# A change to a kernel

A Trainium2 kernel in raw Bass. Each change is traced through the code before it is run; then its result is given, and at the end why.

## The inputs

From the reference program:

~~~python
kernel_name = 'mk_xattn_seq_d2_seqx_r8_70f1e6'
~~~

The reference program's inputs, by name, type and shape:

~~~text
x: float32 [32, 64, 256]
ctx_2048: float32 [32, 64, 256]
mask_BxS2_ik0: int32 [32, 64]
L0_xattn_q_w: float32 [256, 256]
L0_xattn_q_b: float32 [256]
L0_xattn_kv_w: float32 [256, 512]
L0_xattn_kv_b: float32 [512]
L0_xattn_out_w: float32 [256, 256]
L0_xattn_out_b: float32 [256]
L0_xattn_postnorm_w: float32 [256]
L0_xattn_mlp_w1: float32 [256, 1024]
L0_xattn_mlp_b1: float32 [1024]
L0_xattn_mlp_w2: float32 [1024, 256]
L0_xattn_mlp_b2: float32 [256]
L1_xattn_gamma: float32 [64]
L1_xattn_beta: float32 [64]
L1_xattn_Wq: float32 [512, 64]
L1_xattn_bq: float32 [512]
L1_xattn_Wkv: float32 [1024, 64]
L1_xattn_bkv: float32 [1024]
L1_xattn_Wo: float32 [64, 512]
L1_xattn_bo: float32 [64]
~~~

## The kernel

This version passes the check below. Parts that the changes do not touch are left out, as marked.

~~~python
from contextlib import ExitStack
import concourse.bass as bass
from concourse import mybir
F32 = mybir.dt.float32
F32R = mybir.dt.float32r
BF16 = mybir.dt.bfloat16
I32 = mybir.dt.int32
ALU = mybir.AluOpType
ACT = mybir.ActivationFunctionType
AX = mybir.AxisListType
NB = 32
GB = 4
NG = NB // GB
T = NB * 8
# ... lines 15 to 28 stand in the diff
UA = (76, 300)
# ... lines 30 to 36 stand in the diff
SMW = 815
class Plan:
    def __init__(self):
        self.steps, self.made = [], set()
        self.idle, self.place = [(b, None) for b in range(7)], {}
        self.before, self.emptied = {}, {}
        self.keep = 0
# ... lines 44 to 51 stand in the diff
        self.emptied[use] = by
        self.idle.append((self.place[use], by))
def plan():
    pl = Plan()
    step, take, give = pl.step, pl.take, pl.give
    steady = [False]
    def pause(k):
        for _ in range(SP[k] if steady[0] else 1):
            yield
    def room(k):
        while len(pl.idle) < k + pl.keep:
            yield "wait"
    def evac(name, *use):
        step(name, *use[1:])
        give(*use)
# ... lines 67 to 118 left out
        for _ in late or ():
            pass
    def layer0_mlp(g):
# ... lines 122 to 144 left out
        for c in range(6):
# ... lines 146 to 149 left out
            if c >= 2:
                yield from pause(18)
            if c < 4:
                step("gs", g, c)
                yield from pause(19)
# ... lines 155 to 207 stand in the diff
        if k >= HEAD[0] and na < 2 or k >= HEAD[3] and na < HEAD[5]:
            na += 1
            next(a, None)
    for _ in layer0_mlp(0):
        if nb == L1AT:
            for what in ("M", "WS", "uu"):
                take(what)
# ... lines 215 to 217 left out
        while na < HEAD[2] * nb / HEAD[1]:
            na += 1
            next(a, None)
    for _ in prep(0):
        if na < HEAD[2] + HEAD[6]:
            na += 1
# ... lines 224 to 230 stand in the diff
            evac("E", "S", u)
# ... lines 232 to 237 stand in the diff
        elif u % 2:
            step("P", u)
            if u % 8 == 7:
                step("fin", u // 8)
    lags = (0, LX, LE, LN, LT, LU, LV)
    steady[0], pl.keep = True, RES
    turn = {j: 8 * GB * (j - 1) + SH[j - 1] for j in range(1, NG)}
    work = {"att": [a, 0, CHA * HEAD[4] / 100, 0, 7 * turn[1]]}
    pos = [0]
    for at in range(7 * T + 1):
        t_ = at // 7
        j = t_ // (8 * GB) + 1
        pos.append(pos[-1] + (1 if j < NG and turn[j] <= t_ < 8 * GB * (j - 1) + CUT else WA))
    def run(key, at):
        w = work.get(key)
        if w is not None:
            a, b = w[3], w[4]
            part = (pos[at + 1] - pos[a]) / (pos[b] - pos[a]) if key == "att" else (at - a + 1) / (b - a)
            while w[1] < w[2] * part:
                if next(w[0], None) == "wait":
                    break
                w[1] += 1
    def complete(key):
        w = work.pop(key, None)
        if w is None:
            return
        pl.keep = 0
        for k, v in enumerate(w[0]):
            assert k < 500
            if v == "wait":
# ... lines 268 to 273 stand in the diff
        for j in range(1, NG):
            if t_ == turn[j]:
                complete("att")
                work["mlp"] = [layer0_mlp(j), 0, CH0, 7 * t_, 7 * (8 * GB * (j - 1) + CUT)]
                if j + 1 < NG:
                    work["att"] = [layer0_att(j + 1), 0, CHA, 7 * t_, 7 * turn[j + 1]]
        for i, k in enumerate(ORD):
            if 0 <= t_ - lags[k] < T:
                stage(k, t_ - lags[k])
# ... lines 283 to 289 stand in the diff
            complete("prep")
    return pl
class Waits:
    def __init__(self, engine):
        self.engine, self.had = engine, {}
    def wait_ge(self, sem, value):
        if value > self.had.get(sem.name, 0):
            self.had[sem.name] = value
            self.engine.wait_ge(sem, value)
def build(nc, hT, xn_d, ctx_d, msk_d, qw_d, kvw_d, ow_d, w1_d, w2_d, l1_d, sm_d, out_d):
    with ExitStack() as es:
        def sb(name, shape, dt=F32):
            return es.enter_context(nc.sbuf_tensor(name, shape, dt))
        def sem(name):
            return es.enter_context(nc.semaphore(name))
        bank = [es.enter_context(nc.psum_tensor(f"bank{i}", [128, 512], F32)) for i in range(8)]
# ... lines 306 to 309 left out
            return small[:, a:a + n]
        wq = [sb(f"wq{i}", [128, 2, 256], F32R) for i in range(2)]
        wk = [sb(f"wk{i}", [128, 2, 256], F32R) for i in range(2)]
        wv = [sb(f"wv{i}", [128, 2, 256], F32R) for i in range(2)]
# ... lines 314 to 322 stand in the diff
        mrow = [sb(f"mrow{i}", [128, GB, 64], BF16) for i in range(2)]
        onesb = sb("onesb", [128, 128], BF16)
        hraw = sb("hraw", [128, 2, GB, 128])
        hh = [sb(f"hh{i}", [128, 2, GB, 128], F32R) for i in range(2)]
        xnat = sb("xnat", [128, 2, 256])
        xo = sb("xo", [128, 2, 256])
        kT = sb("kT", [128, 2, GB, 128])
# ... lines 330 to 339 left out
        AO = sb("AO", [128, 2, GB, 64])
        aos = [sb(f"aos{i}", [128, 2, GB, 64], F32R) for i in range(2)]
        yy = sb("yy", [128, 2, 256])
        ss = sb("ss", [128, 2])
        rr = sb("rr", [128, 2])
        ynT = [sb(f"ynT{i}", [128, 2, 256], F32R) for i in range(2)]
# ... lines 346 to 354 stand in the diff
        dd = sb("dd", [128, 1])
        ee = sb("ee", [128, 1])
        rstd = sb("rstd", [128, 1])
        aa = sb("aa", [128, 1])
        mb = sb("mb", [128, 1])
# ... lines 360 to 367 stand in the diff
        E1 = [E1b[:, i] for i in range(4)]
# ... lines 369 to 376 stand in the diff
        stage = VWb[:, :, :, :].rearrange("p a b c -> p (a b c)").rearrange("p (k n) -> p k n", k=8)
        l1w = E1b[0:64, :, :, :].rearrange("p w a n -> p w (a n)")
        y1 = [sb(f"y1{i}", [128, 256]) for i in range(2)]
        def f(ap):
            return ap.bitcast(F32)
        pl = plan()
        place, steps = pl.place, pl.steps
        d_sm, d_q, d_k, d_v, d_o, d_w1, d_w2, d_l1, d_mk, d_h, d_x, d_c = (
            sem(n) for n in ("d_sm", "d_q", "d_k", "d_v", "d_o", "d_w1", "d_w2", "d_l1", "d_mk", "d_h", "d_x", "d_c"))
        d_out = [sem("d_out0"), sem("d_out1")]
        pool_init, dve_init, dve_own = sem("pool_init"), sem("dve_init"), sem("dve_own")
        pe_steps, dve_steps, act_steps, pool_steps = (
            sem(n) for n in ("pe_steps", "dve_steps", "act_steps", "pool_steps"))
        def on_pool(g, m):
            return g > 0 or m == 0
# ... lines 392 to 406 stand in the diff
            return pe_steps, in_pe[step]
        def act(*step):
            return act_steps, in_act[step]
        def dve(*step):
            return dve_steps, in_dve[step]
        def pool(*step):
            return pool_steps, in_pool[step]
        def qd_of(g, b, m):
            return pool("qd", g, b, m) if on_pool(g, m) else dve("qd", g, b, m)
        def sn_of(g, b, m):
            return pool("sn", g, b, m) if on_pool(g, m) else dve("sn", g, b, m)
        def done(step):
# ... lines 419 to 424 stand in the diff
            i = GB * g + b - k
            return (i // GB, i % GB) if i >= 0 else None
        block = es.enter_context(nc.Block())
        @block.sync
        def _(e):
            w = Waits(e)
            def load_h(g):
                e.dma_start(hraw[:, :, :, :], hT[g].rearrange("p (k b t) -> p k b t", k=2, b=GB)).then_inc(d_h, 16)
            def load_mask(g):
                e.dma_start(mski[:, :, :], msk_d[:, g * GB:(g + 1) * GB, :]).then_inc(d_mk, 16)
            def load_x(g):
# ... lines 436 to 443 stand in the diff
            e.dma_start(stk[:, 1, :, :], kvw_d[1].rearrange("(k p) n -> p k n", p=128)).then_inc(d_v, 16)
            e.dma_start(small[:, :], sm_d).then_inc(d_sm, 16)
            load_mask(0)
            load_x(0)
            load_ctx(0)
            e.dma_start(sto[:, :, :], ow_d.rearrange("(k p) n -> p k n", p=128)).then_inc(d_o, 16)
            e.dma_start(stw1[:, :, :], w1_d.rearrange("(k p) n -> p k n", p=128)).then_inc(d_w1, 16)
            e.dma_start(stage[:, :, :], w2_d.rearrange("(k p) n -> p k n", p=128)).then_inc(d_w2, 16)
            e.dma_start(l1w[:, :, :], l1_d.rearrange("w o n -> o w n")).then_inc(d_l1, 16)
            for name, *key in steps:
                if name == "h" and key[0] + 1 < NG:
                    g = key[0]
                    w.wait_ge(*dve("h", g))
                    load_h(g + 1)
                    load_mask(g + 1)
                elif name == "load" and key[0] < NG:
# ... lines 460 to 466 stand in the diff
                    w.wait_ge(*dve("fin", *key))
                    e.dma_start(out_d[2 * p:2 * p + 2].rearrange("b c s -> (b c) s"), y1[p % 2][:, :]).then_inc(
                        d_out[p % 2], 16)
            w.wait_ge(d_out[0], 16 * (NB // 4))
            w.wait_ge(d_out[1], 16 * (NB // 4))
        @block.tensor
        def _(e):
            w = Waits(e)
            def mm(out, lhsT, rhs, start, stop):
                return e.matmul(out, lhsT, rhs, start=start, stop=stop, skip_group_check=True)
# ... lines 477 to 480 left out
            def take(*use):
                if pl.before[use]:
                    w.wait_ge(*done(pl.before[use]))
                return bank[place[use]]
            def both(b, col, n, lhsT, rhs, start, stop):
                for a in range(0, 128, 64):
                    t = mm(b[a:a + 64, col:col + n], lhsT, rhs, start, stop)
                return t
            W = l1w[:, :, :].rearrange("o w (h c) -> o w h c", h=8)
            for name, *key in steps:
                if name == "obt":
                    pb = take("obt")
                    vb = sm("vb")
                    w.wait_ge(d_o, 16)
                    w.wait_ge(d_sm, 16)
                    mm(pb[:, 0:256], vb[:, 0:1].to_broadcast([128, 128]), sto[:, 0, :], True, False)
                    mm(pb[:, 0:256], vb[:, 1:2].to_broadcast([128, 128]), sto[:, 1, :], False, True).then_inc(pe_steps, 1)
                elif name == "M":
                    pb = take("M")
                    w.wait_ge(d_l1, 16)
                    for h in range(8):
                        t = both(pb, h * 64, 64, W[:, 0, h, :], W[:, 1, h, :], h == 0, h == 7)
                    t.then_inc(pe_steps, 1)
                elif name == "WS":
                    pb = take("WS")
                    for h in range(8):
                        t = both(pb, h * 64, 64, W[:, 2, h, :], W[:, 3, h, :], h == 0, h == 7)
                    t.then_inc(pe_steps, 1)
                elif name == "uu":
                    pb = take("uu")
# ... lines 511 to 517 stand in the diff
                elif name == "K":
                    g, m = key
                    pb = take("K", g, m)
                    w.wait_ge(dve_init, 2)
# ... lines 522 to 526 left out
                    t.then_inc(pe_steps, 1)
                elif name == "Q":
# ... lines 529 to 536 left out
                    t.then_inc(pe_steps, 1)
# ... lines 538 to 599 left out
                elif name == "W1":
# ... lines 601 to 610 left out
                    t.then_inc(pe_steps, 1)
                elif name == "W2":
# ... lines 613 to 615 left out
                    w.wait_ge(*pool("gs", g, d))
                    w.wait_ge(*dve("w2", 3))
# ... lines 618 to 622 left out
                    t.then_inc(pe_steps, 1)
                elif name == "avg":
                    p, = key
                    pb = take("avg", p)
                    w.wait_ge(d_sm, 16)
                    w.wait_ge(*dve("bn", p))
                    mm(pb[:, 0:1], sm("avg"), mv[:, 0:1], True, True).then_inc(pe_steps, 1)
                elif name == "var":
                    p, = key
                    pb = bank[place["avg", p]]
# ... lines 633 to 668 stand in the diff
                    r = u % 4
                    pb = take("T", u)
                    w.wait_ge(*pool("N", u))
# ... lines 672 to 675 left out
                    t.then_inc(pe_steps, 1)
                elif name == "P" and key[0] % 2:
                    u, = key
                    n, s = u // 8, (u // 8) % 2
                    for j in range(2):
                        w.wait_ge(*free("vw", n, j))
                        for tt in (u - 1, u):
                            h, c = tt % 8, 64 * (tt % 2)
                            w.wait_ge(*free("T", tt))
# ... lines 685 to 691 stand in the diff
            w = Waits(e)
            mine = [0]
            def own(instruction):
                mine[0] += 1
                instruction.then_inc(dve_own, 1)
                return mine[0]
            def split(hi, lo, src):
                t = own(e.tensor_copy(hi, src))
                w.wait_ge(dve_own, t)
                return e.tensor_tensor(lo, src, f(hi), ALU.subtract)
            w.wait_ge(d_h, 16)
            split(hh[0][:, :, :, :], hh[1][:, :, :, :], hraw[:, :, :, :]).then_inc(dve_init, 1)
            w.wait_ge(d_k, 16)
            split(wk[0][:, :, :], wk[1][:, :, :], stk[:, 0, :, :]).then_inc(dve_init, 1)
            w.wait_ge(d_q, 16)
            split(wq[0][:, :, :], wq[1][:, :, :], stq[:, :, :]).then_inc(dve_init, 1)
            w.wait_ge(d_v, 16)
            split(wv[0][:, :, :], wv[1][:, :, :], stk[:, 1, :, :]).then_inc(dve_init, 1)
            for name, *key in steps:
                if name == "h":
                    g, = key
                    if g:
                        w.wait_ge(d_h, 16 * (g + 1))
# ... lines 715 to 751 left out
                elif name == "sn":
# ... lines 753 to 756 left out
                    if not on_pool(g, m):
                        w.wait_ge(dve_own, own(t))
                        t = e.tensor_tensor(E0[r][:, c, :], E0[r][:, c, :],
                                            rs0[r][:, c].unsqueeze(2).to_broadcast([128, 4, 128]), ALU.mult)
                    t.then_inc(dve_steps, 1)
                elif name == "o1":
# ... lines 763 to 765 left out
                    w.wait_ge(*act("o0", g, b))
                    e.scalar_tensor_tensor(AO[:, :, b, :], o[:, :, 1, :], sm("par")[:, 1:2], tmpo[r][:, :, :],
                                           ALU.mult, ALU.add).then_inc(dve_steps, 1)
                elif name == "obt":
                    w.wait_ge(d_o, 16)
                    split(wo[0][:, :, :], wo[1][:, :, :], sto[:, :, :])
                    bk = place["obt",]
                    w.wait_ge(*pe("obt"))
                    e.tensor_tensor(obt[:, :], bank[bk][:, 0:256], sm("ob"), ALU.add).then_inc(dve_steps, 1)
                elif name == "w1":
                    z = slice(256 * key[0], 256 * key[0] + 256)
                    w.wait_ge(*pool("pw"))
                    split(w1[0][:, :, z], w1[1][:, :, z], stw1[:, :, z]).then_inc(dve_steps, 1)
                elif name == "w2":
                    z = slice(2 * key[0], 2 * key[0] + 2)
                    w.wait_ge(d_w2, 16)
                    split(w2[0][:, z, :], w2[1][:, z, :], stage[:, z, :]).then_inc(dve_steps, 1)
# ... lines 783 to 803 stand in the diff
                    w.wait_ge(*free("o", g, GB - 1))
                    if g:
                        w.wait_ge(*pe("O", g - 1))
                    split(aos[0][:, :, :, :], aos[1][:, :, :, :], AO[:, :, :, :]).then_inc(dve_steps, 1)
                elif name == "yy":
# ... lines 809 to 811 left out
                    w.wait_ge(*pool("xo", g))
                    t = own(e.tensor_tensor(yy[:, :, :], bank[bk][:, :].rearrange("p (u n) -> p u n", u=2),
                                            xo[:, :, :], ALU.add))
                    w.wait_ge(dve_own, t)
# ... lines 816 to 818 left out
                    w.wait_ge(dve_own, t)
                    e.tensor_scalar(rr[:, :], ss[:, :], 1e-6, None, ALU.add).then_inc(dve_steps, 1)
                elif name == "yn":
                    g, = key
                    w.wait_ge(*pool("yy", g))
                    for u in range(2):
                        t = e.tensor_scalar(yy[:, u, :], yy[:, u, :], rr[:, u:u + 1], None, ALU.mult)
                    t.then_inc(dve_steps, 1)
                elif name == "ye":
# ... lines 828 to 830 left out
                    e.tensor_tensor(ynT[1][:, :, :], bank[bk][:, :].rearrange("p (k t) -> p k t", k=2),
                                    f(ynT[0][:, :, :]), ALU.subtract).then_inc(dve_steps, 1)
                elif name == "W1e":
# ... lines 834 to 836 left out
                    if g:
                        w.wait_ge(*pool("gs", g - 1, 3))
                    e.tensor_tensor(hm[:, 2 * c:2 * c + 2, :], bank[bk][:, :].rearrange("p (i t) -> p i t", i=2),
                                    sm("b1")[:, 2 * c:2 * c + 2].unsqueeze(2).to_broadcast([128, 2, 256]),
                                    ALU.add).then_inc(dve_steps, 1)
                elif name == "gs":
                    g, c = key
                    z = slice(2 * (c % 2), 2 * (c % 2) + 2)
                    w.wait_ge(*act("gelu", g))
# ... lines 846 to 849 left out
                    e.tensor_copy(gs[0][:, z, :], hm[:, 2 * c:2 * c + 2, :]).then_inc(dve_steps, 1)
                elif name == "X1":
                    g, = key
                    bk = place["W2", g, 0]
                    w.wait_ge(*pe("W2", g, 3))
                    w.wait_ge(*pool("xo", g))
                    for u in range(2):
# ... lines 857 to 868 stand in the diff
                    t = own(e.bn_stats(st6[:, :], X1[p % 4][:, :]))
                    w.wait_ge(dve_own, t)
                    e.bn_aggr(mv[:, :], st6[:, :]).then_inc(dve_steps, 1)
                elif name == "dd":
# ... lines 873 to 875 left out
                    w.wait_ge(dve_own, t)
                    t = own(e.tensor_tensor(dd[:, :], mv[:, 0:1], mu[:, :], ALU.subtract))
                    w.wait_ge(dve_own, t)
                    e.scalar_tensor_tensor(ee[:, :], dd[:, :], dd[:, 0:1], mv[:, 1:2], ALU.mult,
                                           ALU.add).then_inc(dve_steps, 1)
                elif name == "rstd":
# ... lines 882 to 884 left out
                    e.tensor_scalar(rstd[:, :], bank[bk][:, 2:3], 1e-5, None, ALU.add).then_inc(dve_steps, 1)
                elif name == "xn":
                    p, = key
                    w.wait_ge(*pool("rstd", p))
                    t = own(e.tensor_tensor(aa[:, :], rstd[:, :], sm("gamma"), ALU.mult))
                    w.wait_ge(dve_own, t)
                    t = own(e.tensor_tensor(mb[:, :], mu[:, :], aa[:, :], ALU.mult))
# ... lines 892 to 927 stand in the diff
                    u, = key
                    w.wait_ge(*free("S", u))
                    e.reciprocal(rs1[u % 4][:, :], sum1[u % 4][:, :]).then_inc(dve_steps, 1)
                elif name == "U" and not on_act(key[0]):
# ... lines 932 to 940 stand in the diff
                    o = OB[:, s * 256:(s + 1) * 256]
                    z = 64 - a
                    w.wait_ge(*pv(8 * n + 7))
                    if p >= 2:
                        w.wait_ge(d_out[p % 2], 16 * (p // 2))
                    t = own(e.scalar_tensor_tensor(y1[p % 2][a:a + 64, :], o[a:a + 64, :], cbias[a:a + 64, 0:1],
                                                   X1[p % 4][a:a + 64, :], ALU.add, ALU.add))
                    w.wait_ge(dve_own, t)
                    e.tensor_tensor(y1[p % 2][a:a + 64, :], o[z:z + 64, :], y1[p % 2][a:a + 64, :],
                                    ALU.add).then_inc(dve_steps, 1)
        @block.scalar
        def _(e):
            w = Waits(e)
            for name, *key in steps:
                if name == "Ke":
# ... lines 956 to 958 left out
                    w.wait_ge(d_sm, 16)
                    if g:
                        w.wait_ge(*pe("s", g - 1, GB - 1, 1))
                    e.activation(kT[:, m, :, :], bank[bk][:, :].rearrange("p (b t) -> p b t", b=GB), ACT.Identity,
                                 bias=sm("kb")[:, m:m + 1], scale=1.0).then_inc(act_steps, 1)
# ... lines 964 to 970 left out
                elif name == "sexp":
# ... lines 972 to 976 left out
                    for j in range(4):
                        jj = 4 * m + j
                        t = e.activation(E0[r][:, jj, :], bank[bk][:, j * 128:(j + 1) * 128], ACT.Exp,
                                         bias=nm0[r][:, jj:jj + 1], scale=1.0, accum_out=sum0[r][:, jj:jj + 1])
                    t.then_inc(act_steps, 1)
                elif name == "te":
# ... lines 983 to 987 left out
                    e.copy(PT0[:, 4 * m:4 * m + 4, :], bank[bk][:, :].rearrange("p (j t) -> p j t", j=4)).then_inc(act_steps, 1)
                elif name == "o0":
# ... lines 990 to 992 left out
                    if back(g, b, 2):
                        w.wait_ge(*free("o", *back(g, b, 2)))
                    e.activation(tmpo[b % 2][:, :, :], o[:, :, 0, :], ACT.Copy, bias=0.0,
                                 scale=sm("par")[:, 0:1]).then_inc(act_steps, 1)
                elif name == "ye":
# ... lines 998 to 1000 left out
                        w.wait_ge(*pe("W1", g - 1, 3))
                    e.copy(ynT[0][:, :, :], bank[place["y", g]][:, :].rearrange("p (k t) -> p k t", k=2)).then_inc(act_steps, 1)
                elif name == "gelu":
# ... lines 1004 to 1036 stand in the diff
                    w.wait_ge(*dve("X", u))
                    if u >= 4:
                        w.wait_ge(*pe("T", u - 4))
                    for i in range(2):
                        t = e.activation(E1[r][:, i, :], bank[bk][:, i * 256:(i + 1) * 256], ACT.Exp,
                                         bias=nm1[r][:, i:i + 1], scale=1.0, accum_out=sum1[r][:, i:i + 1])
                    t.then_inc(act_steps, 1)
                elif name == "U" and on_act(key[0]):
# ... lines 1045 to 1053 stand in the diff
            e.memset(onesb[:, :], 1.0)
            e.memset(mrow[0][:, :, :], 0.0)
            e.memset(mrow[1][:, :, :], 0.0).then_inc(pool_init, 1)
            for name, *key in steps:
                if name == "pw":
                    w.wait_ge(d_w1, 16)
                    w.wait_ge(d_sm, 16)
# ... lines 1061 to 1063 left out
                    t.then_inc(pool_steps, 1)
                elif name == "qd" and on_pool(key[0], key[2]):
                    g, b, m = key
                    w.wait_ge(*free("Q", g))
                    if back(g, b, 2):
                        w.wait_ge(*pe("s", *back(g, b, 2), 1))
                    e.tensor_tensor(QD[b % 2][:, m, :, :], qT[:, m, b, :].unsqueeze(1).to_broadcast([128, 8, 64]),
                                    sm("hm").unsqueeze(2).to_broadcast([128, 8, 64]), ALU.mult).then_inc(pool_steps, 1)
                elif name == "sn" and on_pool(key[0], key[2]):
                    g, b, m = key
                    r, c = b % 2, slice(4 * m, 4 * m + 4)
                    w.wait_ge(*dve("sn", g, b, m))
                    e.tensor_tensor(E0[r][:, c, :], E0[r][:, c, :],
                                    rs0[r][:, c].unsqueeze(2).to_broadcast([128, 4, 128]), ALU.mult).then_inc(pool_steps, 1)
                elif name == "xo":
                    g, = key
                    w.wait_ge(d_x, 16 * (g + 1))
                    w.wait_ge(*free("obt"))
                    if g:
                        w.wait_ge(*dve("yy", g - 1))
                    e.tensor_tensor(xo[:, :, :], xnat[:, :, :], obt[:, :].unsqueeze(1).to_broadcast([128, 2, 256]),
                                    ALU.add)
                    e.tensor_tensor(xnat[:, :, :], xnat[:, :, :], sm("b2").unsqueeze(1).to_broadcast([128, 2, 256]),
                                    ALU.add).then_inc(pool_steps, 1)
                elif name == "yy":
                    g, = key
                    w.wait_ge(*dve("yy", g))
                    e.tensor_tensor(rr[:, :], rr[:, :], sm("mh"), ALU.pow).then_inc(pool_steps, 1)
                elif name == "gs":
                    g, c = key
# ... lines 1094 to 1104 stand in the diff
                    w.wait_ge(*free("avg", p))
                    e.tensor_tensor(rstd[:, :], rstd[:, :], sm("mh")[:, 0:1], ALU.pow).then_inc(pool_steps, 1)
                elif name == "N":
                    u, = key
                    w.wait_ge(*dve("N", u))
                    e.tensor_tensor(E1[u % 4][:, :, :], E1[u % 4][:, :, :],
                                    rs1[u % 4][:, :].unsqueeze(2).to_broadcast([128, 2, 256]), ALU.mult).then_inc(pool_steps, 1)
def kernel(x, ctx_2048, mask_BxS2_ik0, L0_xattn_q_w, L0_xattn_q_b, L0_xattn_kv_w, L0_xattn_kv_b, L0_xattn_out_w,
# ... lines 1113 to 1120 left out
    ctx = np.asarray(ctx_2048)
# ... lines 1122 to 1167 left out
~~~

## The check

Each version is built for the chip and then run in the instruction-level simulator with its race detector on. The run must end, and the outputs must be finite and agree with the reference within bounds. A version can fail by a data race, a semaphore race, a deadlock, NaN or inf, wrong values, a read of memory that it has not written, or a refusal by the build. The simulator fills memory that was never written with NaN and refuses most reads of bytes that still belong to an earlier tile.

## Change 1, to the kernel above

~~~diff
--- before.py
+++ after.py
@@ -15,14 +15,14 @@
 NEG = -1.0e30
 OFF, OFF0 = 8, 5
 CUT = 24
-ORD = (2, 1, 4, 3, 0, 5, 6)
+ORD = (2, 1, 4, 3, 0, 6, 5)
 MIC = (0, 2, 5, 6, 7, 8, 8, 9, 10, 13, 16, 17, 19, 21, 23, 24, 24)
 CHA = 68
 LX = 1
 PRI = (0, 1, 2)
 L1AT = 2
 EV = (1, 1, 0, 1, 0, 0, 0, 1)
-RES = 1
+RES = 2
 WA = 1.3
 LATE = 2
 HEAD = (20, 25, 25, 42, 42, 5, 13)
@@ -30,7 +30,7 @@
 SH = (6, 1, 0, 4, 2, 6, 10)
 MIC0 = (0, 1, 3, 4, 5, 6, 7, 7, 8, 10, 11, 12, 13, 14, 15, 16, 17)
 SP = (2, 1, 1, 0, 2, 1, 1, 1, 1, 2, 1, 1, 2, 1, 2, 0, 3, 2, 1, 4, 2, 0, 0, 1, 2, 1, 0, 2, 2, 1, 2, 2, 2, 1, 1, 1, 1, 5)
-CH0, CH1, LE, LN, LT, LU, LV = (96, 27, 2, 3, 5, 6, 7)
+CH0, CH1, LE, LN, LT, LU, LV = (96, (15, 3), 2, 3, 5, 6, 8)
 SM = dict(qb=(0, 2), kb=(2, 2), vb=(4, 2), b1=(6, 8), pw=(14, 2), gamma=(16, 1), beta=(17, 1),
           bo=(18, 1), bq=(19, 8), bv=(27, 8), par=(35, 2), hm=(37, 8), ob=(45, 256), b2=(301, 256),
           ident=(557, 128), avg=(685, 128), mh=(813, 2))
@@ -44,8 +44,9 @@
     def step(self, name, *key):
         self.steps.append((name, *key))
         self.made.add((name, *key))
-    def take(self, name, *key):
-        self.place[(name, *key)], self.before[(name, *key)] = self.idle.pop(0)
+    def take(self, name, *key, banks=None):
+        for use in banks or [(name, *key)]:
+            self.place[use], self.before[use] = self.idle.pop(0)
         self.step(name, *key)
     def give(self, *use, by=None):
         by = by or self.steps[-1]
@@ -155,53 +156,40 @@
         yield from pause(20)
         step("X1", g)
         give("W2", g, 0)
-        step("C", g)
-        yield from pause(21)
         step("load", g + 1)
         yield from pause(22)
-    normed = set()
     def norm_pair(p):
-        normed.add(p)
         step("bn", p)
-        yield from pause(23)
+        yield
         yield from room(1)
         take("avg", p)
-        yield from pause(24)
+        yield
         step("dd", p)
-        yield from pause(25)
+        yield
         step("var", p)
-        yield from pause(26)
+        yield
         evac("rstd", "avg", p)
-        yield from pause(27)
+        yield
         step("xn", p)
-        yield from pause(28)
+        yield
     def prep(n):
-        if n // 2 not in normed:
+        if n % 2 == 0:
             yield from norm_pair(n // 2)
-        yield from pause(29)
-        step("xs", n)
-        yield from pause(30)
-        step("xl", n)
-        yield from pause(31)
-        for c in range(2):
-            yield from room(1)
-            take("q", n, c)
-            yield from pause(32)
-            for d in range(2):
-                step("qh", n, c, d)
-                yield from pause(33)
-            for d in range(2):
-                step("ql", n, c, d)
-                yield from pause(34)
-            give("q", n, c, by=("ql", n, c, 1))
-            yield from pause(35)
+            for c in range(2):
+                yield from room(2)
+                take("q", n // 2, c, banks=[("q", n, c), ("q", n + 1, c)])
+                yield
+                for m in (n, n + 1):
+                    evac("qe", "q", m, c)
+                    yield
         while n >= 2 and ("P", 8 * (n - 2) + 7) not in pl.made:
             yield "wait"
+        yield from room(2)
+        take("vw", n, banks=[("vw", n, 0), ("vw", n, 1)])
+        yield
         for j in range(2):
-            yield from room(1)
-            take("vw", n, j)
-            yield from pause(36)
             evac("vwe", "vw", n, j)
+            yield
         yield from pause(37)
     a, na, nb = layer0_att(1), 0, 0
     for k, _ in enumerate(layer0_att(0)):
@@ -224,7 +212,11 @@
             next(a, None)
     def stage(k, u):
         if k == 0:
-            take("S", u)
+            if u % 2 == 0:
+                if u % (8 * GB) == 0 and u + 8 * GB < 8 * NB:
+                    step("ctx", u // (8 * GB) + 1)
+                need(2)
+                take("S", u, banks=[("S", u), ("S", u + 1)])
         elif k == 1:
             step("X", u)
         elif k == 2:
@@ -232,6 +224,7 @@
         elif k == 3:
             step("N", u)
         elif k == 4:
+            need(1)
             take("T", u)
         elif k == 5:
             evac("U", "T", u)
@@ -268,6 +261,13 @@
                 for o in work.values():
                     o[1] += next(o[0], None) != "wait"
         pl.keep = RES
+    def need(k):
+        for _ in range(100):
+            if len(pl.idle) >= k:
+                return
+            for o in work.values():
+                o[1] += next(o[0], None) != "wait"
+        assert False
     for t_ in range(T + LV):
         n, h = divmod(t_, 8)
         g, tg = divmod(t_, 8 * GB)
@@ -283,7 +283,7 @@
             for key in [("mlp", "att", "prep")[k] for k in PRI] if t_ < T else ():
                 run(key, 7 * t_ + i)
             if n + 1 < NB and "prep" not in work and i == 6 and h < 7 and (n % GB < GB - 1 or "mlp" not in work):
-                work["prep"] = [prep(n + 1), 0, CH1, 7 * t_ + i + 1, 7 * (8 * n + 8)]
+                work["prep"] = [prep(n + 1), 0, CH1[(n + 1) % 2], 7 * t_ + i + 1, 7 * (8 * n + 8)]
         if tg == CUT - 1:
             complete("mlp")
         if h == 7:
@@ -314,9 +314,9 @@
         wo = [sb(f"wo{i}", [128, 2, 256], F32R) for i in range(2)]
         w1 = [sb(f"w1{i}", [128, 2, 1024], F32R) for i in range(2)]
         w2 = [sb(f"w2{i}", [128, 8, 256], F32R) for i in range(2)]
-        MM = [sb(f"MM{i}", [128, 512], F32R) for i in range(2)]
-        WS = sb("WS", [128, 512], F32R)
-        uu = sb("uu", [128, 8])
+        MM = sb("MM", [128, 512])
+        WS = sb("WS", [128, 512])
+        uu = sb("uu", [128, 4])
         cbias = sb("cbias", [128, 1])
         obt = sb("obt", [128, 256])
         mski = sb("mski", [1, GB, 64], I32)
@@ -346,9 +346,7 @@
         hm = sb("hm", [128, 8, 256])
         gs = [sb(f"gs{i}", [128, 4, 256], F32R) for i in range(2)]
         X1 = [sb(f"X1{i}", [128, 256]) for i in range(4)]
-        craw = sb("craw", [128, GB, 256])
-        CH = [sb(f"CH{i}", [128, GB, 256], F32R) for i in range(2)]
-        CL = [sb(f"CL{i}", [128, GB, 256], F32R) for i in range(2)]
+        ctx = [sb(f"ctx{i}", [128, GB, 256]) for i in range(2)]
         st6 = sb("st6", [128, 6])
         mv = sb("mv", [128, 2])
         mu = sb("mu", [128, 1])
@@ -360,8 +358,7 @@
         bb = sb("bb", [128, 1])
         xnb = sb("xnb", [128, 2, 256])
         xnrm = [xnb[:, i] for i in range(2)]
-        XS = [sb(f"XS{i}", [128, 256], F32R) for i in range(2)]
-        QS = [sb(f"QS{i}", [128, 8, 256], F32R) for i in range(2)]
+        QS = [sb(f"QS{i}", [128, 2, 4, 256]) for i in range(2)]
         VWb = sb("VWb", [128, 2, 2, 512])
         VW = [VWb[:, i] for i in range(2)]
         E1b = sb("E1b", [128, 4, 2, 256])
@@ -369,8 +366,8 @@
         nm1 = [sb(f"nm1{i}", [128, 2]) for i in range(4)]
         sum1 = [sb(f"sum1{i}", [128, 2]) for i in range(4)]
         rs1 = [sb(f"rs1{i}", [128, 2]) for i in range(4)]
-        PT1b = sb("PT1b", [128, 3, 2, 256])
-        PT1 = [PT1b[:, i] for i in range(3)]
+        PT1b = sb("PT1b", [128, 4, 2, 256])
+        PT1 = [PT1b[:, i] for i in range(4)]
         sto = xnb[:, :, :]
         stk, stq = PT1b[:, 0:2], PT1b[:, 2]
         stw1 = hm[:, :, :].rearrange("p k n -> p (k n)").rearrange("p (k n) -> p k n", k=2)
@@ -392,15 +389,15 @@
         def on_act(u):
             return EV[u % 8] or u >= UA[0] and u % 4 == 1 or u >= UA[1] and u % 4 == 2
         PE_DOES = set("obt M WS uu K Q V s t o O y W1 W2 avg var q vw S T P".split())
-        ACT_DOES = set("Ke Ve sexp te o0 ye gelu xs qh E".split())
-        DVE_DOES = set("h Qe smax sn o1 obt w1 w2 Me WSe uue xo yy yn ye W1e gs X1 C bn dd rstd xn xl ql X N fin".split())
-        POOL_DOES = set("pw xo yy gs C rstd N".split())
+        ACT_DOES = set("Ke Ve sexp te o0 ye gelu E".split())
+        DVE_DOES = set("h Qe smax sn o1 obt w1 w2 Me WSe uue xo yy yn ye W1e gs X1 bn dd rstd xn X N fin".split())
+        POOL_DOES = set("pw xo yy gs rstd N".split())
         def numbered(does):
             return {s: k + 1 for k, s in enumerate(s for s in steps if does(*s))}
         in_pe = numbered(lambda name, *key: name in PE_DOES and (name != "P" or key[0] % 2))
-        in_act = numbered(lambda name, *key: name in ACT_DOES or name == "vwe" and key[1] == 0 or
+        in_act = numbered(lambda name, *key: name in ACT_DOES or name in ("qe", "vwe") and key[1] == 0 or
                           name == "U" and on_act(key[0]))
-        in_dve = numbered(lambda name, *key: name in DVE_DOES or name == "vwe" and key[1] == 1 or
+        in_dve = numbered(lambda name, *key: name in DVE_DOES or name in ("qe", "vwe") and key[1] == 1 or
                           name == "U" and not on_act(key[0]) or name == "qd" and not on_pool(key[0], key[2]))
         in_pool = numbered(lambda name, *key: name in POOL_DOES or name in ("qd", "sn") and on_pool(key[0], key[2]))
         def pe(*step):
@@ -419,6 +416,8 @@
             return dve(*step) if step in in_dve else act(*step)
         def free(*use):
             return done(pl.emptied[use])
+        def sc(u):
+            return pe("S", u & ~1)
         def pv(u):
             return pe("P", u | 1)
         def back(g, b, k):
@@ -436,8 +435,8 @@
                 e.dma_start(xnat[:, :, :], xn_d[g].rearrange("(u p) s -> p u s", p=128)).then_inc(d_x, 16)
             def load_ctx(g):
                 src = ctx_d[g * GB:(g + 1) * GB].rearrange("b c s -> c b s")
-                e.dma_start(craw[0:64, :, :], src).then_inc(d_c, 16)
-                e.dma_start(craw[64:128, :, :], src).then_inc(d_c, 16)
+                e.dma_start(ctx[g % 2][0:64, :, :], src).then_inc(d_c, 16)
+                e.dma_start(ctx[g % 2][64:128, :, :], src).then_inc(d_c, 16)
             load_h(0)
             e.dma_start(stk[:, 0, :, :], kvw_d[0].rearrange("(k p) n -> p k n", p=128)).then_inc(d_k, 16)
             e.dma_start(stq[:, :, :], qw_d.rearrange("(k p) n -> p k n", p=128)).then_inc(d_q, 16)
@@ -460,7 +459,10 @@
                     g = key[0]
                     w.wait_ge(*free("W2", g - 1, 0))
                     load_x(g)
-                    w.wait_ge(*pool("C", g - 1))
+                elif name == "ctx":
+                    g = key[0]
+                    if g >= 2:
+                        w.wait_ge(*sc(8 * GB * (g - 1) - 1))
                     load_ctx(g)
                 elif name == "fin" and key[0] % 2:
                     p = key[0] // 2
@@ -511,7 +513,8 @@
                     bq, bv = sm("bq"), sm("bv")
                     w.wait_ge(d_sm, 16)
                     for h in range(8):
-                        both(pb, h, 1, W[:, 1, h, :], bq[0:64, h:h + 1], h == 0, h == 7)
+                        a = 64 * (h % 2)
+                        mm(pb[a:a + 64, h // 2:h // 2 + 1], W[:, 1, h, :], bq[0:64, h:h + 1], h < 2, h >= 6)
                     for h in range(8):
                         t = both(pb, 8, 1, W[:, 3, h, :], bv[0:64, h:h + 1], False, h == 7)
                     t.then_inc(pe_steps, 1)
@@ -633,36 +636,36 @@
                     w.wait_ge(*dve("dd", p))
                     mm(pb[:, 2:3], sm("avg"), ee[:, :], True, True).then_inc(pe_steps, 1)
                 elif name == "q":
-                    n, c = key
-                    s = n % 2
-                    pb = take("q", n, c)
-                    w.wait_ge(*dve("xl", n))
+                    p, c = key
+                    pa, pb = take("q", 2 * p, c), take("q", 2 * p + 1, c)
+                    w.wait_ge(*dve("xn", p))
                     w.wait_ge(*free("M"))
                     for i in range(2):
                         pr = 2 * c + i
-                        sl = pb[:, i * 256:(i + 1) * 256]
-                        mm(sl, MM[0][:, pr * 128:(pr + 1) * 128], XS[s][:, :], i == 0, False)
-                        t = mm(sl, MM[1][:, pr * 128:(pr + 1) * 128], XS[s][:, :], False, True)
+                        for a, bk in ((0, pa), (64, pb)):
+                            t = mm(bk[:, i * 256:(i + 1) * 256], MM[a:a + 64, pr * 128:(pr + 1) * 128],
+                                   xnrm[p % 2][a:a + 64, :], i == 0, i == 1)
                     t.then_inc(pe_steps, 1)
                 elif name == "vw":
-                    n, j = key
+                    n, = key
                     g, bg = n // GB, n % GB
-                    pb = take("vw", n, j)
+                    pa, pb = take("vw", n, 0), take("vw", n, 1)
                     w.wait_ge(*free("WS"))
-                    w.wait_ge(*pool("C", g))
-                    mm(pb[:, :], CH[g % 2][:, bg, j * 128:(j + 1) * 128], WS[:, :], True, False)
-                    mm(pb[:, :], CL[g % 2][:, bg, j * 128:(j + 1) * 128], WS[:, :], False, True).then_inc(pe_steps, 1)
+                    w.wait_ge(d_c, 32 * (g + 1))
+                    mm(pa[:, :], ctx[g % 2][0:64, bg, 0:128], WS[0:64, :], True, True)
+                    mm(pb[:, :], ctx[g % 2][64:128, bg, 128:256], WS[64:128, :], True, True).then_inc(pe_steps, 1)
                 elif name == "S":
                     u, = key
                     n, h = divmod(u, 8)
-                    s, g, bg = n % 2, n // GB, n % GB
-                    pb = take("S", u)
+                    g, bg = n // GB, n % GB
+                    pa, pb = take("S", u), take("S", u + 1)
                     w.wait_ge(*free("q", n, h // 4))
-                    w.wait_ge(*pool("C", g))
+                    w.wait_ge(d_c, 32 * (g + 1))
                     for i in range(2):
-                        a = QS[s][:, h, i * 128:(i + 1) * 128]
-                        mm(pb[:, i * 256:(i + 1) * 256], a, CH[g % 2][:, bg, :], i == 0, False)
-                        t = mm(pb[:, i * 256:(i + 1) * 256], a, CL[g % 2][:, bg, :], False, True)
+                        for a, bk in ((0, pa), (64, pb)):
+                            t = mm(bk[:, i * 256:(i + 1) * 256],
+                                   QS[n // 2 % 2][a:a + 64, n % 2, h // 2, i * 128:(i + 1) * 128],
+                                   ctx[g % 2][a:a + 64, bg, :], i == 0, i == 1)
                     t.then_inc(pe_steps, 1)
                 elif name == "T":
                     u, = key
@@ -685,7 +688,7 @@
                             if n:
                                 w.wait_ge(*dve("fin", n - 1))
                             t = mm(OB[c:c + 64, s * 256:(s + 1) * 256], VW[s][:, j, h * 64:(h + 1) * 64],
-                                   PT1[tt % 3][:, j, :], h < 2 and j == 0, h >= 6 and j == 1)
+                                   PT1[tt % 4][:, j, :], h < 2 and j == 0, h >= 6 and j == 1)
                     t.then_inc(pe_steps, 1)
         @block.vector
         def _(e):
@@ -783,21 +786,15 @@
                 elif name == "Me":
                     bk = place["M",]
                     w.wait_ge(*pe("M"))
-                    t = own(e.tensor_scalar(MM[0][:, :], bank[bk][:, :], 0.125, None, ALU.mult))
-                    w.wait_ge(dve_own, t)
-                    e.scalar_tensor_tensor(MM[1][:, :], bank[bk][:, :], 0.125, f(MM[0][:, :]), ALU.mult,
-                                           ALU.subtract).then_inc(dve_steps, 1)
+                    e.tensor_scalar(MM[:, :], bank[bk][:, :], 0.125, None, ALU.mult).then_inc(dve_steps, 1)
                 elif name == "WSe":
                     bk = place["WS",]
                     w.wait_ge(*pe("WS"))
-                    t = own(e.tensor_copy(WS[:, :], bank[bk][:, :]))
-                    w.wait_ge(dve_own, t)
-                    e.tensor_tensor(WS[64:128, :], bank[bk][64:128, :], f(WS[64:128, :]),
-                                    ALU.subtract).then_inc(dve_steps, 1)
+                    e.tensor_copy(WS[:, :], bank[bk][:, :]).then_inc(dve_steps, 1)
                 elif name == "uue":
                     bk = place["uu",]
                     w.wait_ge(*pe("uu"))
-                    e.tensor_scalar(uu[:, :], bank[bk][:, 0:8], 0.125, None, ALU.mult)
+                    e.tensor_scalar(uu[:, :], bank[bk][:, 0:4], 0.125, None, ALU.mult)
                     e.tensor_tensor(cbias[:, :], bank[bk][:, 8:9], sm("bo"), ALU.add).then_inc(dve_steps, 1)
                 elif name == "xo":
                     g, = key
@@ -857,12 +854,6 @@
                         t = e.tensor_tensor(X1[(2 * g + u) % 4][:, :], bank[bk][:, u * 256:(u + 1) * 256],
                                             xnat[:, u, :], ALU.add)
                     t.then_inc(dve_steps, 1)
-                elif name == "C":
-                    g, = key
-                    w.wait_ge(d_c, 32 * (g + 1))
-                    if g >= 2:
-                        w.wait_ge(*pe("S", 8 * GB * (g - 1) - 1))
-                    e.tensor_copy(CH[g % 2][:, :, :], craw[:, :, :]).then_inc(dve_steps, 1)
                 elif name == "bn":
                     p, = key
                     w.wait_ge(*free("W2", p // 2, 0))
@@ -892,36 +883,28 @@
                     w.wait_ge(dve_own, t)
                     t = own(e.tensor_tensor(bb[:, :], sm("beta"), mb[:, :], ALU.subtract))
                     w.wait_ge(dve_own, t)
+                    if p >= 2:
+                        w.wait_ge(*pe("q", p - 2, 1))
                     e.tensor_scalar(xnrm[p % 2][:, :], X1[p % 4][:, :], aa[:, 0:1], bb[:, 0:1], ALU.mult,
                                     ALU.add).then_inc(dve_steps, 1)
-                elif name == "xl":
-                    n, = key
-                    o, s = 64 * (n % 2), n % 2
-                    q = 64 - o
-                    w.wait_ge(*act("xs", n))
-                    e.tensor_tensor(XS[s][q:q + 64, :], xnrm[(n // 2) % 2][o:o + 64, :], f(XS[s][o:o + 64, :]),
-                                    ALU.subtract).then_inc(dve_steps, 1)
-                elif name == "ql":
-                    n, c, d = key
-                    s, bk = n % 2, place["q", n, c]
-                    w.wait_ge(*act("qh", n, c, 1))
-                    for j in (2 * d, 2 * d + 1):
-                        h, a = 4 * c + j, 64 * (j % 2)
-                        z = 64 - a
-                        sl = bank[bk][a:a + 64, 256 * (j // 2):256 * (j // 2) + 256]
-                        t = e.scalar_tensor_tensor(QS[s][z:z + 64, h, :], sl, uu[a:a + 64, h:h + 1],
-                                                   f(QS[s][a:a + 64, h, :]), ALU.add, ALU.subtract)
-                    t.then_inc(dve_steps, 1)
+                elif name == "qe" and key[1] == 1:
+                    n, c = key
+                    w.wait_ge(*pe("q", n // 2, c))
+                    w.wait_ge(*free("uu"))
+                    if n >= 4:
+                        w.wait_ge(*sc(8 * (n - 4) + 7))
+                    e.tensor_tensor(QS[n // 2 % 2][:, n % 2, 2:4, :],
+                                    bank[place["q", n, c]][:, :].rearrange("p (i t) -> p i t", i=2),
+                                    uu[:, 2:4].unsqueeze(2).to_broadcast([128, 2, 256]), ALU.add).then_inc(dve_steps, 1)
                 elif name == "vwe" and key[1] == 1:
                     n, j = key
-                    bk = place["vw", n, j]
-                    w.wait_ge(*pe("vw", n, j))
+                    w.wait_ge(*pe("vw", n))
                     if n >= 2:
                         w.wait_ge(*pv(8 * (n - 2) + 7))
-                    e.tensor_copy(VW[n % 2][:, 1, :], bank[bk][:, :]).then_inc(dve_steps, 1)
+                    e.tensor_copy(VW[n % 2][:, 1, :], bank[place["vw", n, j]][:, :]).then_inc(dve_steps, 1)
                 elif name == "X":
                     u, = key
-                    w.wait_ge(*pe("S", u))
+                    w.wait_ge(*sc(u))
                     e.tensor_reduce(nm1[u % 4][:, :], bank[place["S", u]][:, :].rearrange(
                         "p (i t) -> p i t", i=2), AX.X, ALU.max, negate=True).then_inc(dve_steps, 1)
                 elif name == "N":
@@ -932,9 +915,9 @@
                     u, = key
                     bk = place["T", u]
                     w.wait_ge(*pe("T", u))
-                    if u >= 3:
-                        w.wait_ge(*pv(u - 3))
-                    e.tensor_copy(PT1[u % 3][:, :, :], bank[bk][:, :].rearrange("p (j t) -> p j t", j=2)).then_inc(dve_steps, 1)
+                    if u >= 4:
+                        w.wait_ge(*pv(u - 4))
+                    e.tensor_copy(PT1[u % 4][:, :, :], bank[bk][:, :].rearrange("p (j t) -> p j t", j=2)).then_inc(dve_steps, 1)
                 elif name == "fin":
                     n, = key
                     p, a, s = n // 2, 64 * (n % 2), n % 2
@@ -1004,33 +987,23 @@
                     g, = key
                     w.wait_ge(*free("W1", g, 3))
                     e.activation(hm[:, :, :], hm[:, :, :], ACT.Gelu_apprx_tanh).then_inc(act_steps, 1)
-                elif name == "xs":
-                    n, = key
-                    o, s = 64 * (n % 2), n % 2
-                    w.wait_ge(*dve("xn", n // 2))
-                    if n >= 2:
-                        w.wait_ge(*pe("q", n - 2, 1))
-                    e.copy(XS[s][o:o + 64, :], xnrm[(n // 2) % 2][o:o + 64, :]).then_inc(act_steps, 1)
-                elif name == "qh":
-                    n, c, d = key
-                    s, bk = n % 2, place["q", n, c]
-                    w.wait_ge(*pe("q", n, c))
+                elif name == "qe" and key[1] == 0:
+                    n, c = key
+                    bk = place["q", n, c]
+                    w.wait_ge(*pe("q", n // 2, c))
                     w.wait_ge(*free("uu"))
-                    if n >= 2:
-                        w.wait_ge(*pe("S", 8 * (n - 1) - 1))
-                    for j in (2 * d, 2 * d + 1):
-                        h, a = 4 * c + j, 64 * (j % 2)
-                        sl = bank[bk][a:a + 64, 256 * (j // 2):256 * (j // 2) + 256]
-                        t = e.activation(QS[s][a:a + 64, h, :], sl, ACT.Identity, bias=uu[a:a + 64, h:h + 1],
-                                         scale=1.0)
+                    if n >= 4:
+                        w.wait_ge(*sc(8 * (n - 4) + 7))
+                    for i in range(2):
+                        t = e.activation(QS[n // 2 % 2][:, n % 2, i, :], bank[bk][:, i * 256:(i + 1) * 256],
+                                         ACT.Identity, bias=uu[:, i:i + 1], scale=1.0)
                     t.then_inc(act_steps, 1)
                 elif name == "vwe" and key[1] == 0:
                     n, j = key
-                    bk = place["vw", n, j]
-                    w.wait_ge(*pe("vw", n, j))
+                    w.wait_ge(*pe("vw", n))
                     if n >= 2:
                         w.wait_ge(*pv(8 * (n - 2) + 7))
-                    e.copy(VW[n % 2][:, 0, :], bank[bk][:, :]).then_inc(act_steps, 1)
+                    e.copy(VW[n % 2][:, 0, :], bank[place["vw", n, j]][:, :]).then_inc(act_steps, 1)
                 elif name == "E":
                     u, = key
                     r, bk = u % 4, place["S", u]
@@ -1045,9 +1018,9 @@
                     u, = key
                     bk = place["T", u]
                     w.wait_ge(*pe("T", u))
-                    if u >= 3:
-                        w.wait_ge(*pv(u - 3))
-                    e.copy(PT1[u % 3][:, :, :], bank[bk][:, :].rearrange("p (j t) -> p j t", j=2)).then_inc(act_steps, 1)
+                    if u >= 4:
+                        w.wait_ge(*pv(u - 4))
+                    e.copy(PT1[u % 4][:, :, :], bank[bk][:, :].rearrange("p (j t) -> p j t", j=2)).then_inc(act_steps, 1)
         @block.gpsimd
         def _(e):
             w = Waits(e)
@@ -1094,11 +1067,6 @@
                     z = slice(2 * (c % 2), 2 * (c % 2) + 2)
                     w.wait_ge(*dve("gs", g, c))
                     e.tensor_tensor(gs[1][:, z, :], hm[:, 2 * c:2 * c + 2, :], f(gs[0][:, z, :]),
-                                    ALU.subtract).then_inc(pool_steps, 1)
-                elif name == "C":
-                    g, = key
-                    w.wait_ge(*dve("C", g))
-                    e.tensor_tensor(CL[g % 2][:, :, :], craw[:, :, :], f(CH[g % 2][:, :, :]),
                                     ALU.subtract).then_inc(pool_steps, 1)
                 elif name == "rstd":
                     p, = key
~~~

### Trace

1. Hunks in order.
 - Constants: `ORD` swaps P and U, `RES` is 2, `CH1` is a pair, `LV` is 8.
 - Plan: `take` may take two banks. `C`, `xs`, `xl`, `qh`, `ql` go. `prep` issues `q` per pair of n, `qe` evacuations, and one two-bank `vw`. `S` is taken in pairs after `need(2)`. A new step `ctx` stands at every 32nd u.
 - Buffers: `MM`, `WS`, `uu` become plain F32. `craw`, `CH`, `CL`, `XS` go. `ctx[2]` comes in, `QS` is reshaped, `PT1` has 4 slots.
 - Numbering: `qe` splits between ACT (c=0) and DVE (c=1), and `sc(u)` is added.
 - Sync: `load_ctx` writes `ctx[g % 2]`, and the wait on `pool("C", g - 1)` goes.
 - PE, DVE, ACT: bodies for `uu`, `q`, `vw`, `S`, `P`, `Me`, `WSe`, `uue`, `qe`, `vwe`, `X`, `U`, `xn`; Pool only loses `C`.

2. Space. `CH`, `CL` (16 KiB), `craw` (4), `XS` (2) and about 4 KiB of `MM` and `uu` changes are set against `ctx` (8 KiB) and `PT1` (+2 KiB). `QS` stays at 16 KiB, so the total falls.

3. Does `uu` keep its sums? Head 0 starts on partitions 0-63 and head 1 on 64-127, both in column 0. Each start clears its quadrants across the bank. Heads 2 to 5 then meet clear bits in columns 1 and 2 and overwrite, and heads 6 and 7 do so in column 3. Column 8 is overwritten at h=0 and accumulated after that. `uu` has 4 columns and reads `0:4`. The sums are intact.

4. `q`, p=0, c=0: rows 0-63 (n=0) write pa, and rows 64-127 (n=1) write pb. Two row tiles go to two banks, which the PSUM rule requires. `MM` holds M on both halves, because `both` wrote it so. Columns `pr * 128` give heads 2pr and 2pr+1 on the two output halves, matching `uu[:, pr]` and `QS[..., h // 2]`. The start at i=0 clears the bank, and i=1 overwrites its other columns. Correct.

5. `QS` reuse. n=4 writes slot `[0][:, 0]`, last used by n=0. `sc(8 * (n - 4) + 7)` is sc(7) = S(6), which covers heads 6 and 7. Both `qe` branches carry that wait.

6. `S`, u=0: pa gets head 0 and pb gets head 1. `X` waits on `sc(u)`, and `E` waits on `X`. Both banks' earlier uses are waited for through `take("S", u)` and `take("S", u + 1)`. The step key is ("S", 0), and `u & ~1` finds it. Nothing is lost here.

7. `PT1`, 4 slots. U(4) waits `pv(0)`, which is P(1). P(1) stands at t=9 and U(4) at t=11, so this is no cycle. U(5) at t=12 also needs P(1). P(u) reads slots u-1 and u, already filled at t=u+7. No deadlock arises from the swap in `ORD`.

8. `xn`, p=2 writes `xnrm[0]`. The added `pe("q", p - 2, 1)` covers the PE reads of p=0, in place of the removed `xs` chain. Aliases: slot 3 of `PT1b` is outside `stk` and `stq`. `VWb` was `stage`, and PE waited for `dve("w2", 3)` in W2 before `vw`. Those reads are closed.

9. `ctx` bytes. Load g=2 overwrites `ctx[0]`. Its wait is `sc(31)` = S(30), the last S of n=3. `vw(3)` is completed before S(24). The Trainium skill's TensorE page has matmuls completing in program order, so every read of `ctx[0]` is over. The data is ordered there.

10. Now the semaphore. Every `load_ctx` adds 32 to the one `d_c`. `vw` and `S` wait `32 * (g + 1)`. Is load g known to have landed before load g+1 may increment?
 - Before: step `load`, key 1, waited `pool("C", 0)`, then DVE `C`, then `d_c >= 32`. That chain finished load 0 before load 1 was issued.
 - After: `ctx` 1 comes at u=0. `if g >= 2` is false, so Sync issues `load_ctx(1)` with no wait of its own.

11. Can an earlier Sync wait supply the order? Sync's earlier items are `h` steps (DVE `h`) and `load` 1, waiting `free("W2", 0, 0)`, which is `X1` of g=0. In the plan, `layer0_mlp(0)` and its `load` 1 precede `prep(0)`, where the first printed `d_c` wait stands (`vw` of n=0). `X1(0)` waits on `pe("W2", 0, 3)` and `pool("xo", 0)`, of which `xo` needs `d_x` and `obt`. None of the printed waits in that chain concerns `d_c`. Some `h` and attention lines are left out, but the printed users of `ctx` are only `vw` and `S`. The first `fin` that Sync waits for is `fin(1)`, long after `ctx` 1.

12. So, as far as the printed waits on `d_c` show, load 0's two DMAs and load 1's two DMAs may be in flight together, and PE's wait for 32 could then be met by, say, 16 from one half of load 0 and 16 from load 1. The Trainium skill's DMA page says that completion is not FIFO per issuing engine, and that two DMAs in flight on one semaphore can pass a wait early. Being queued on Sync first does not by itself help.

13. Does it heal later? `ctx` 2 waits S(30), which itself waited only for 32. The wait for 64 comes first in `vw(4)`. `prep(4)` must find P(23) made, and P(23) stands at t=31, after S(30) at t=30. So load 2 may also increment before the wait for 64 has passed. The pattern repeats in every group.

14. In time, load 0 ends long before u=0, so values would very likely be right. The fault is the missing order, which a detector sees whatever the timing. If the early increments did count, `vw` could read a `ctx` buffer while its load still writes it; that is the same cause.

15. Remaining places. `vw` writes two row tiles into two banks. `need` advances generators only from `stage`, so there is no re-entry; whether its assert holds depends on counts in lines left out. The two-bank `take` records `before` for both.

16. Weighing: bank, alias and layout changes close. What stays open is `d_c`, whose ordering wait went with `C`. The forecast is a semaphore race at the first wait on `d_c`, 32 against the increments of `load_ctx(1)`.

Verdict before the run: it fails with a semaphore race (chance of passing: 22 in 100).

### Result

The version failed with a semaphore race.

~~~text
SemaphoreRace: PE (I-1384) waits for semaphore $111 d_c >= 64, which can be met by SP (I-73) (incremented it to 48), SP (I-74) (incremented it to 64) and also by SP (I-74) (incremented it to 64), SP (I-83) (incremented it to 80): on hardware the wait may pass after either.
~~~

## Trying a fix

Step 13 found it: PE's wait is for group 1's 64; SP I-73 and I-74 are `load_ctx(1)`, I-83 belongs to `load_ctx(2)`. Sync must see `d_c >= 32 * g` before issuing load g, which orders its increments after all counted ones in every group.

~~~diff
--- before.py
+++ after.py
@@ -464,4 +464,5 @@
                     if g >= 2:
                         w.wait_ge(*sc(8 * GB * (g - 1) - 1))
+                    w.wait_ge(d_c, 32 * g)
                     load_ctx(g)
                 elif name == "fin" and key[0] % 2:
~~~

Before load g only loads 0 to g-1 have been issued, worth exactly 32 * g, so Sync's wait counts them all and cannot be met early. PE's wait for the same count is then unambiguous. No cycle arises, because those loads need nothing later from Sync, and no space changes. The `sc` wait still guards the reused bytes. The remaining risk is a second fault, in left-out lines or values, that this race hid. Chance of passing: 83 in 100.

The patched version passed the check.

The patched version passed, so the order that step 13 found missing is supplied. The patch cures the fault: `w.wait_ge(d_c, 32 * g)` holds Sync until loads 0 to g-1 have landed. It gives up the overlap of two successive `ctx` loads and keeps the rest of the change. Its effect at g=1 was not tested alone, and the version was not run on a chip.

## Why change 1 failed

A counted wait on DMA increments that nothing else shows landed is safe from a later one only if that increment is ordered after the wait or after the increments it counted; the message shows neither order. The Trainium skill's DMA page gives the reason: DMAs in flight on one semaphore can fill each other's count. Before the change, `pool("C", g - 1)` supplied the order.

A chip is exposed too: by that page the wait can pass with part of `ctx[1]` stale, though load 1 very likely lands long before (not run).

The trace in hindsight. The forecast of a semaphore race was right. Step 13 decided it.

Step 16, "the first wait on `d_c`, 32", is false as to the report: the message names 64. Whether the wait for 32 is also exposed, as steps 10 to 12 argue, stays open: step 11 rests partly on left-out lines, and the patched version orders load 1 too.

Step 13's "repeats in every group" is too wide: group 7, the last, has no later load.

Step 2's "about 4 KiB of `MM` and `uu` changes" is false: `MM` falls from 4096 to 2048 bytes per partition and `uu` from 32 to 16.

Step 1 is false in two details: `uu` was plain F32 before and only shrinks from 8 columns to 4, and no `ctx` step stands at u=224, where `u + 8 * GB < 8 * NB` is false.

Step 7's times for U are false: `LU` is 6, so U(4) stands at t=10 and U(5) at t=11. P(1) at t=9 still comes first, so its conclusion holds.

Step 14's timing is a guess. The patched version's pass settles the `need` assert that step 15 left open.

To carry over. When a change removes a stage that stood between a double-buffered load and its reuse, check that each later DMA increment on the shared semaphore is still ordered after the wait for the earlier load, or after the increments which that wait counts; a wait that protects only the buffer bytes does not order the count.
